# A change to a kernel

A Trainium2 kernel in raw Bass. Each change is traced through the code before it is run; then its result is given, and at the end why.

## The inputs

From the reference program:

~~~python
kernel_name = 'mk_flamingo_gated_d2_seqx_r8_c36bc8'
~~~

The reference program's inputs, by name, type and shape:

~~~text
x: float32 [8, 56, 128]
ctx_1024: float32 [8, 1500, 128]
g_xattn: float32 [2]
g_ffn: float32 [2]
L0_xattn_Wq: float32 [128, 128]
L0_xattn_bq: float32 [128]
L0_xattn_Wk: float32 [128, 128]
L0_xattn_bk: float32 [128]
L0_xattn_Wv: float32 [128, 128]
L0_xattn_bv: float32 [128]
L0_xattn_Wo: float32 [128, 128]
L0_xattn_bo: float32 [128]
L0_ffn_Wr: float32 [128, 8]
L0_ffn_W1: float32 [8, 128, 512]
L0_ffn_b1: float32 [8, 512]
L0_ffn_W2: float32 [8, 512, 128]
L0_ffn_b2: float32 [8, 128]
L1_xattn_Wk: float32 [128, 128]
L1_xattn_Wv: float32 [128, 128]
L1_xattn_bv: float32 [128]
L1_xattn_Wq: float32 [128, 128]
L1_xattn_bq: float32 [128]
L1_xattn_Wo: float32 [128, 128]
L1_xattn_bo: float32 [128]
L1_ffn_w1: float32 [512, 128]
L1_ffn_conv_w: float32 [512, 1, 3]
L1_ffn_conv_b: float32 [512]
L1_ffn_w2: float32 [128, 512]
~~~

## The kernel

This version passes the check below. Parts that the changes do not touch are left out, as marked.

~~~python
import concourse.bass as bass
from concourse import mybir
from contextlib import ExitStack
NB, SQ, D = 8, 56, 128
SK = 1500
NTOK = NB * SQ
H, DH = 16, 8
KT, NT = 125, 12
CH, NCH = 500, 3
TPC = NT // NCH
HQ = H * SQ
QG, GC = 4, 224
RT = HQ // 128
VG, VC = 6, 168
OC = 2 * VC
DEN = 24
TT, NTT = 112, 4
E, F, FC = 8, 512, 4
SP1 = SQ + 2
LAG = 4
MAGIC = 12582912.0
EARLY = {}
LATE = {}
def _offsets(table, parts):
    at = 0
    for name, n in parts:
        table[name] = (at, n)
        at += n
    return at
EARLY_N = _offsets(EARLY, [("ident", 128), ("sel", 128), ("sel2", 128), ("mask", H), ("first", E), ("wq", D), ("wk", D),
                           ("wv", D), ("bq", 1), ("bk", 1), ("bv", 1), ("bo", 1), ("gates", 4)])
LATE_N = _offsets(LATE, [("wo", D), ("woslot", 6 * D), ("wr", E), ("wq1", D), ("wk1", D), ("wv1", D),
                         ("wo1", D), ("bq1", 1), ("bv1", 1), ("bo1", 1), ("convw", FC * 3), ("convb", FC),
                         ("b1", E * FC), ("b2", D), ("fw1", F), ("fw2", F)])
def flamingo_kernel(nc, x_d, ctx_d, early_d, late_d, w1_d, w2_d, out_d):
    fp32, f32r, bf16 = mybir.dt.float32, mybir.dt.float32r, mybir.dt.bfloat16
    ALU, ACT, AX = mybir.AluOpType, mybir.ActivationFunctionType, mybir.AxisListType
    with ExitStack() as ctx:
        def sb(name, shape, dt=fp32):
            return ctx.enter_context(nc.sbuf_tensor(name, shape, dt))
        sems = {}
        def sem(name):
            if name not in sems:
                sems[name] = ctx.enter_context(nc.semaphore(name))
            return sems[name]
        early = sb("early", [128, EARLY_N])
        late = sb("late", [128, LATE_N])
        def ea(name):
            a, n = EARLY[name]
            return early[:, a:a + n]
        def la(name):
            a, n = LATE[name]
            return late[:, a:a + n]
        ident = ea("ident")
        ctx_nat = sb("ctx_nat", [128, 2, NT * D])
# ... lines 56 to 69 left out
        o_cur = sb("o_cur", [128, 2, OC])
        w1_sb = sb("w1_sb", [128, E * F])
        x_tok = sb("x_tok", [TT, NTT, D])
        xn = sb("xn", [TT, NTT, D])
# ... lines 74 to 91 left out
        with ExitStack() as layer0:
            sb0 = lambda name, shape: layer0.enter_context(nc.sbuf_tensor(name, shape, f32r))
            k_hi = sb0("k_hi", [128, 2, SK])
            k_lo = sb0("k_lo", [128, 2, SK])
            k_st = sb0("k_st", [128, 2, QG, SK])
        ctxT_1 = sb("ctxT_1", [128, 2, SK])
        ctx_late = sb("ctx_late", [128, NB // 2 - 1, 2, NT * D])
        with ExitStack() as experts:
            sbe = lambda name, shape: experts.enter_context(nc.sbuf_tensor(name, shape, f32r))
            w2_lo = sbe("w2_lo", [128, 3, F])
            h_hi = sbe("h_hi", [128, LAG + 1, NTOK])
            h_lo = sbe("h_lo", [128, LAG + 1, NTOK])
        ctxT_2 = sb("ctxT_2", [128, 2, SK])
        three = lambda a: a[:, :, :].rearrange("p a c -> p (a c)")[:, 0:3 * F].rearrange("p (a c) -> p a c", a=3)
        w1_hi, w1_lo, w2_hi = three(qd_hi), three(qd_lo), three(q_st)
        x_hi, x_lo = q_hi, q_lo
        y_T = q_f
        w2_sb = v_aug[:, :, :, :, :].rearrange("p a t g c -> p (a t g c)")[:, 0:E * F]
        hid = [probs[:, 0:2, :].rearrange("p a c -> p (a c)"),
               o_all[:, :, :].rearrange("p b c -> p (b c)")[:, 0:FC * NTOK]]
        v_flat = v_aug[:, :, :, :, :].rearrange("p a t g c -> p (a t g c)")
        p_row = v_flat[:, 0:SK]
        p_T = v_flat[:, 1536:3072]
        ctx_pair = [ctx_nat[:, :, :]] + [ctx_late[:, i, :, :] for i in range(NB // 2 - 1)]
        ctxT_pair = [ctx_T[:, :, :], ctxT_1[:, :, :], ctxT_2[:, :, :], ctx_T[:, :, :]]
        qt_pad = hid[1][:, 0:NB * 64].rearrange("p (b q) -> p b q", q=64)
        chosen_y = hid[1][:, 0:NTOK]
        chosen_sb = hid[1][:, NTOK:3 * NTOK].rearrange("p (a c) -> p a c", a=2)
        h_f = hid[0].rearrange("p (a c) -> p a c", a=4)
        qp_T = hid[0][:, 0:NTOK]
        c_nat = hid[0][:, 448:576]
        c_T = hid[0][:, 576:1024].rearrange("p (b q) -> p b q", q=SQ)
        v1_T = hid[0][:, 1024:1472]
        hconv = w1_sb[:, 0:FC * NB * SP1].rearrange("p (c b s) -> p c b s", c=FC, b=NB)
        ps = [ctx.enter_context(nc.psum_tensor(f"bank{i}", [128, 512], fp32)) for i in range(4, 8)]
        ps_all = ctx.enter_context(nc.psum_tensor("banks", [128, 4, 512], fp32))
        bank = [ps_all[:, i, :] for i in range(4)] + [p[:, :] for p in ps]
        SBANK, OBANK, MBANK = 4, 6, 7
        bank_bf = [b.bitcast(bf16) for b in bank]
        xq_view = ctx_nat[0:TT, 0, 0:NTT * D // 2].bitcast(bf16).rearrange("p (k d) -> p k d", k=NTT)
        xqT_view = ctx_nat[:, 0, 512:512 + NTOK // 2].bitcast(bf16)
        hq_view = ctx_T[0:TT, 0, 0:NTT * F // 2].bitcast(bf16)
        hqT_view = ctx_T[:, 1, 0:FC * NTOK // 2].bitcast(bf16)
        hq_f32 = w1_sb[0:TT, FC * NB * SP1:FC * NB * SP1 + NTT * F].rearrange("p (k f) -> p k f", k=NTT)
        x_v = x_d.rearrange("(k p) d -> p k d", p=TT)
        out_v = out_d.rearrange("(k p) d -> p k d", p=TT)
        ctx_v = ctx_d.rearrange("b (p t) d -> b p (t d)", t=NT)
        w1_v = w1_d.rearrange("e d f -> d e f")
        w2_v = w2_d.rearrange("e (c p) d -> p e c d", p=128)
        PIECES = [("T", 0), ("K", 0), ("V", 0), ("T", 1), ("K", 1), ("V", 1), ("T", 2), ("K", 2), ("V", 2)]
        PER_T = [2, 2, 3, 2, 2, 3, 2, 2, 3]
        FIRST = [sum(PER_T[:t]) for t in range(len(PER_T))]
        SROWS = RT * NCH
        FIRST_PIECES = {-2: [("T", 0), ("T", 1), ("T", 2), ("K", 0), ("K", 1), ("K", 2)],
                        -1: [("T", 0), ("T", 1), ("T", 2), ("V", 0), ("V", 1), ("V", 2), ("K", 0), ("K", 1), ("K", 2)]}
        def pieces(b):
            return FIRST_PIECES[b] if isinstance(b, int) and b < 0 else PIECES
        def piece_bank(b, kind, j):
            if isinstance(b, int) and b < 0:
                return pieces(b).index((kind, j)) % 4
            return MBANK
        def steps(eng, body, queries=lambda: None):
            queries()
            body(-1, 0, False, False, True)
            body(-1, 1, False, True, True)
            body(0, 0, True, True, True)
            body(0, 1, True, True, True)
            with eng.Fori(1, NB // 2 - 1) as r:
                body(r, 0, True, True, True)
                body(r, 1, True, True, True)
            body(NB // 2 - 1, 0, True, True, False)
            body(NB // 2 - 1, 1, True, False, False)
        def act_rounds(n):
            return n % 4 != 0
        def piece1_bank(n):
            return n % 4 if n < 18 else 6 + n % 2
        def wait(eng, s, n):
            if isinstance(n, int) and n <= 0:
                return
            eng.wait_ge(s, n)
        block = ctx.enter_context(nc.Block())
        @block.sync
        def _(sp):
            sp.dma_start(x_tok[:, :, :], x_v).then_inc(sem("x_loaded"), 16)
            sp.dma_start(early[:, :], early_d).then_inc(sem("early_loaded"), 16)
            for n in range(2):
                sp.dma_start(ctx_nat[0:KT, n, :], ctx_v[n, :, :]).then_inc(sem(f"ctx_loaded{n}"), 16)
            sp.wait_ge(sem("ones"), 1)
            n = 2 * QG * SK // KT
            sp.dma_start(k_st[96:97, :, :, :].bitcast(fp32).rearrange("p a g (t k) -> p (a g t) k", k=KT), ones[0:n, 0:KT])\
                .then_inc(sem("k_ones"), 16)
            def body(r, par, attn, rows, keys):
                b = 2 * r + par
                o = 1 - par
                n = b + 4 if isinstance(b, int) else 3 * (NB // 2) + par - (NB // 2 + 2) * r
                load = keys and (not isinstance(b, int) or b + 4 < NB)
                if rows:
                    wait(sp, sem("st_done"), NT * b)
                    sp.wait_ge(sem("k_lo_done"), NCH * (b + 2))
                    for g in range(QG):
                        for blk, part in enumerate((k_hi, k_hi, k_lo)):
                            sp.dma_start(k_st[32 * blk:32 * blk + 32, o, g, :].bitcast(fp32),
                                         part[32 * g:32 * g + 32, o, :].bitcast(fp32)).then_inc(sem(f"k_stacked{o}"), 16)
                if rows:
                    sp.wait_ge(sem("qd_done"), b + 2)
                    for g in range(QG):
                        for blk, part in enumerate((qd_hi, qd_lo, qd_hi)):
                            if load and (g, blk) == (QG - 1, 2):
                                sp.wait_ge(sem("t_done"), NCH * (b + 3))
                            sp.dma_start(q_st[32 * blk:32 * blk + 32, o, GC * g:GC * g + GC].bitcast(fp32),
                                         part[32 * g:32 * g + 32, o, GC * g:GC * g + GC].bitcast(fp32))\
                                .then_inc(sem(f"q_stacked{o}"), 16)
                if load:
                    if not rows:
                        sp.wait_ge(sem("t_done"), NCH * (b + 3))
                    sp.dma_start(ctx_nat[0:KT, par, :], ctx_v[n, :, :]).then_inc(sem(f"ctx_loaded{par}"), 16)
                if rows:
                    sp.wait_ge(sem("negrow_done"), b + 2)
                    sp.dma_start(q_st[96:97, o, :].bitcast(fp32).rearrange("a (m c) -> a m c", m=RT),
                                 negrow[:, :].bitcast(fp32)).then_inc(sem(f"q_stacked{o}"), 16)
            steps(sp, body)
            sp.wait_ge(sem("pv_done"), NT * NB)
            sp.dma_start(w2_sb.rearrange("p (e c d) -> p e c d", e=E, c=FC), w2_v).then_inc(sem("w2_loaded"), 16)
            sp.wait_ge(sem("st_done"), NT * NB)
            for p in range(1, NB // 2):
                for bb in range(2):
                    sp.dma_start(ctx_pair[p][0:KT, bb, :], ctx_v[2 * p + bb, :, :]).then_inc(sem(f"pair_loaded{p}"), 16)
            sp.wait_ge(sem("x4_done"), NTT)
            sp.dma_start(out_v, x_tok[:, :, :]).then_inc(sem("stored"), 16)
            sp.wait_ge(sem("stored"), 16)
        @block.tensor
        def _(pe):
            mm, tp = nc.tensor.matmul, nc.tensor.transpose
            def transpose_x(name):
                pe.wait_ge(sem(f"{name}_xn"), 1)
                for k in range(NTT):
                    last = tp(bank[MBANK][:, TT * k:TT * k + TT], xn[:, k, :], ident[0:TT, 0:TT])
                last.then_inc(sem(f"{name}_xnT"), 1)
            def back_to_tokens(name, src):
                pe.wait_ge(sem(f"{name}_y"), 1)
                for k in range(NTT):
                    last = tp(bank[MBANK][0:TT, D * k:D * k + D], src[:, TT * k:TT * k + TT], ident)
                last.then_inc(sem(f"{name}_yT"), 1)
            pe.wait_ge(sem("early_loaded"), 16)
            def queries():
                transpose_x("ln0")
                pe.wait_ge(sem("ln0_xT"), 1)
                mm(bank[OBANK][:, 0:NTOK], ea("wq"), x_T[:, :], start=True, stop=True).then_inc(sem("q_mm"), 1)
            def piece(b, r, par, kind, j, rows, keys):
# ... lines 241 to 244 left out
                held = {(-1, "T", 0): ("k_lo_done", 2), (-1, "T", 1): ("k_lo_done", 3), (-1, "V", 1): ("ctx_T_done", 4),
                        (-1, "V", 2): ("ctx_T_done", 5), (-1, "K", 0): ("ctx_T_done", 6), (-1, "K", 1): ("v_done", 1),
                        (-1, "K", 2): ("v_done", 2)}.get((b, kind, j) if early_step else None)
                if held:
                    pe.wait_ge(sem(held[0]), held[1])
                if kind == "T" and keys:
                    if j == 0:
                        pe.wait_ge(sem(f"ctx_loaded{par}"), 16 * (rn + 1))
                        if not early_step:
                            wait(pe, sem("recip_done"), b - 1)
                    if not early_step:
                        wait(pe, sem("v_done"), NCH * (b + 1) + j)
                    for i in range(TPC):
# ... lines 258 to 264 left out
                if kind == "V" and rows:
                    if keys and not early_step:
                        pe.wait_ge(sem("k_lo_done"), NCH * n + j + 1)
                    elif not keys:
                        wait(pe, sem("v_done"), NCH * (b + 1) + j)
                        if j == 0:
# ... lines 271 to 275 left out
            def values(b, par, t):
# ... lines 277 to 283 left out
                for tile, g, j, at in work:
                    second = int(g >= 4)
                    last = mm(bank[OBANK][32 * j:32 * j + 32, VC * second:VC * second + VC], v_aug[0:KT, par, tile, g, :],
                              probs[0:KT, tile % 3, at:at + VC], start=(t == 0 and not second), stop=(t == NT - 1),
                              skip_group_check=True)
                last.then_inc(sem("pv_done"), 1)
            def denominators(b, par):
                pe.wait_ge(sem("o_done"), b + 1)
                mm(bank[MBANK][:, 0:VC], ea("sel"), o_cur[:, par, 0:VC], start=True, stop=True)
                mm(bank[MBANK][:, VC:OC], ea("sel2"), o_cur[:, par, VC:OC], start=True, stop=True)\
                    .then_inc(sem("den_mm"), 1)
            def body(r, par, attn, rows, keys):
                b = 2 * r + par
                o, ro = 1 - par, r + par
                later = attn and not (isinstance(b, int) and b == 0)
                for t in range(NT):
                    rows_t = iter(range(FIRST[t], FIRST[t] + PER_T[t]) if rows and t < len(PER_T) else ())
                    def row_chunk():
                        u = next(rows_t, None)
                        if u is None:
                            return
                        c, m = u // NCH, u % NCH
                        if u == 0:
                            pe.wait_ge(sem("k_hi_done"), NCH * (b + 2))
                            pe.wait_ge(sem("qd_done"), b + 2)
                            wait(pe, sem("negrow_done"), b + 1)
                        wait(pe, sem("row_done"), SROWS * (b + 1) + u - 1)
                        mm(bank[SBANK + u % 2][:, 0:CH], qd_hi[:, o, 128 * c:128 * c + 128],
                           k_hi[:, o, CH * m:CH * m + CH], start=True, stop=True).then_inc(sem("row_mm"), 1)
                    if attn:
                        if t == 0:
                            if isinstance(b, int) and b == 0:
                                pe.wait_ge(sem("k_ones"), 16)
                                pe.wait_ge(sem("v_done"), NCH)
                                pe.wait_ge(sem("k_lo_done"), 2 * NCH)
                            pe.wait_ge(sem(f"k_stacked{par}"), 16 * 12 * (r + 1))
                            pe.wait_ge(sem(f"q_stacked{par}"), 16 * 13 * (r + 1))
                        wait(pe, sem("exp_done"), NT * b + t - 1)
                        for g in range(QG):
                            last = mm(bank[2 * (t % 2) + g // 2][0:KT, GC * (g % 2):GC * (g % 2) + GC],
                                      k_st[0:97, par, g, KT * t:KT * t + KT], q_st[0:97, par, GC * g:GC * g + GC],
                                      start=True, stop=True)
                        last.then_inc(sem("st_done"), 1)
                    row_chunk()
                    if attn and t >= 1:
                        values(b, par, t - 1)
                    elif later:
                        values(b - 1, o, NT - 1)
                    row_chunk()
                    if t < len(pieces(b)):
                        piece(b, r, par, *pieces(b)[t], rows, keys)
                    row_chunk()
                    if rows and t == 9:
                        pe.wait_ge(sem("max_done"), b + 2)
                        tp(bank[SBANK][0:RT, 0:128], negmax[:, :], ident).then_inc(sem("max_T"), 1)
                    if later and t == 10:
                        if rows:
                            pe.wait_ge(sem("v_done"), NCH * (b + 2))
                        else:
                            pe.wait_ge(sem("recip_done"), b - 1)
                        denominators(b - 1, o)
# ... lines 345 to 383 left out
            def up(n):
                e, c = n // FC, n % FC
                if n >= 4:
                    pe.wait_ge(sem("gelu_done"), n - 3)
                if c == 0:
                    pe.wait_ge(sem("w1_parts"), e + 1)
                bk = bank[n % 4][:, 0:NTOK]
                hi, lo = (w[:, e % 3, 128 * c:128 * c + 128] for w in (w1_hi, w1_lo))
                mm(bk, hi, x_hi[:, :], start=True, stop=False)
                mm(bk, hi, x_lo[:, :], start=False, stop=False)
                mm(bk, lo, x_hi[:, :], start=False, stop=True).then_inc(sem("up_mm"), 1)
            def down(n):
                e, c = n // FC, n % FC
                pe.wait_ge(sem("h_parts"), n + 1)
                if c == 0:
                    pe.wait_ge(sem("w2_parts"), e + 1)
                    if e == 1:
                        pe.wait_ge(sem("acc_b2"), 1)
# ... lines 402 to 408 left out
                bk = bank[4 + e % 2][:, 0:NTOK]
                hi, lo = (w[:, e % 3, D * c:D * c + D] for w in (w2_hi, w2_lo))
                mm(bk, hi, h_hi[:, n % (LAG + 1), :], start=(c == 0), stop=False)
                mm(bk, hi, h_lo[:, n % (LAG + 1), :], start=False, stop=False)
                mm(bk, lo, h_hi[:, n % (LAG + 1), :], start=False, stop=(c == FC - 1)).then_inc(sem("down_mm"), 1)
            pe.wait_ge(sem("ctx1_T"), 12)
            pe.wait_ge(sem("ln1_parts"), 1)
# ... lines 416 to 450 left out
            def transpose_c(p):
                if p == 0:
                    pe.wait_ge(sem("ctx1_T"), 24)
                if p >= 2:
                    pe.wait_ge(sem("c_T"), p - 1)
                pe.wait_ge(sem("c_nat"), p + 1)
                tp(bank[6 + p % 2][:, 0:128], c_nat, ident).then_inc(sem("c_tp"), 1)
# ... lines 458 to 509 left out
            def hidden_transposes(k):
                pe.wait_ge(sem("hq_done"), k + 1)
                for c in range(FC):
                    last = tp(bank_bf[k][:, TT * c:TT * c + TT], hq_view[:, F * k + 128 * c:F * k + 128 * c + 128],
                              ident_bf[0:TT, 0:TT])
                last.then_inc(sem("hq_tp"), 1)
# ... lines 516 to 525 left out
        def _(act):
            A = nc.scalar.activation
            act.wait_ge(sem("early_loaded"), 16)
            A(tgate[:, :], ea("gates"), ACT.Tanh).then_inc(sem("tgate"), 1)
            def queries():
                act.wait_ge(sem("ln0_xnT"), 1)
                A(x_T[:, :], bank[MBANK][:, 0:NTOK], ACT.Copy).then_inc(sem("ln0_xT"), 1)
            def piece(b, r, par, kind, j, rows, keys):
# ... lines 534 to 539 left out
                if kind == "K" and keys:
                    act.wait_ge(sem("k_mm"), NCH * n + j + 1)
                    if j == 0:
                        if not isinstance(b, int) or b >= 0:
                            act.wait_ge(sem(f"k_stacked{par}"), 16 * 12 * (r + 1))
                            act.wait_ge(sem("row_mm"), SROWS * (b + 1))
# ... lines 546 to 556 left out
            def body(r, par, attn, rows, keys):
                b = 2 * r + par
                for t in range(NT):
                    if attn:
                        act.wait_ge(sem("st_done"), NT * b + t + 1)
                        wait(act, sem("pv_done"), NT * b + t - 2 + t % 2)
                        A(probs[0:KT, t % 3, :].rearrange("p (a c) -> p a c", a=2),
                          ps_all[0:KT, 2 * (t % 2):2 * (t % 2) + 2, 0:2 * GC], ACT.Exp).then_inc(sem("exp_done"), 1)
                    if t < len(pieces(b)):
                        piece(b, r, par, *pieces(b)[t], rows, keys)
                    if rows and t == 9:
                        act.wait_ge(sem("max_T"), b + 2)
                        if not isinstance(b, int) or b >= 0:
                            act.wait_ge(sem(f"q_stacked{par}"), 16 * 13 * (r + 1))
                        A(negrow[:, :], bank[SBANK][0:RT, 0:128], ACT.Copy).then_inc(sem("negrow_done"), 1)
            steps(act, body, queries)
            def evac_ctx(first, end):
                for n in range(first, end):
                    act.wait_ge(sem("t1_done"), n + 1)
                    if n == 18:
                        act.wait_ge(sem("s1_mm"), 1)
                    A(ctxT_pair[n // 6][:, n % 6 // NCH, CH * (n % NCH):CH * (n % NCH) + CH],
                      bank[piece1_bank(n)][:, 0:CH], ACT.Copy).then_inc(sem("ctx1_T"), 1)
# ... lines 580 to 589 left out
            def copy_mask(e):
                act.wait_ge(sem("chosen_mm"), e + 1)
                if e >= 2:
                    act.wait_ge(sem("mul_done"), e - 1)
                A(chosen_sb[:, e % 2, :], bank[6 + e % 2][:, 0:NTOK], ACT.Copy).then_inc(sem("chosen_sb"), 1)
            for n in range(E * FC):
                act.wait_ge(sem("up_mm"), n + 1)
                b1 = la("b1")[:, n:n + 1]
                if act_rounds(n):
                    if n > LAG:
                        act.wait_ge(sem("down_mm"), n - LAG)
                    A(h_hi[:, n % (LAG + 1), :], bank[n % 4][:, 0:NTOK], ACT.Gelu, bias=b1).then_inc(sem("h_hi"), 1)
                if n >= 4:
# ... lines 603 to 621 left out
            def pair_exp(p):
                act.wait_ge(sem("max1_done"), p + 1)
                if p >= 1:
                    act.wait_ge(sem("pt_done"), NCH * p)
                A(p_row.rearrange("p (a c) -> p a c", a=NCH), ps_all[:, 0:NCH, 0:CH], ACT.Exp, bias=den1[:, p % 2, 0:1],
                  accum_out=den1[:, p % 2, 1:2]).then_inc(sem("exp1_done"), 1)
            def evac_c(p):
                act.wait_ge(sem("c_tp"), p + 1)
                A(c_T[:, 2 * p:2 * p + 2, :], bank[6 + p % 2][:, 0:128].rearrange("p (b q) -> p b q", b=2)[:, :, 0:SQ], ACT.Copy)\
                    .then_inc(sem("c_T"), 1)
# ... lines 632 to 653 left out
            def silu(c):
                act.wait_ge(sem("conv_done"), c + 1)
                A(hid[1][:, NTOK * c:NTOK * c + NTOK], hid[0][:, NTOK * c:NTOK * c + NTOK], ACT.Silu).then_inc(sem("silu_done"), 1)
# ... lines 657 to 668 left out
                act.wait_ge(sem("hq_tp"), k + 1)
                A(hqT_view[:, FC * TT * k:FC * TT * (k + 1)], bank_bf[k][:, 0:FC * TT], ACT.Copy).then_inc(sem("hq_T"), 1)
        @block.vector
        def _(dve):
            V = nc.vector
            chain = [0]
            def link(ins):
                chain[0] += 1
                ins.then_inc(sem("dve_chain"), 1)
                dve.wait_ge(sem("dve_chain"), chain[0])
            def layernorm(name):
                for k in range(NTT):
                    last = V.bn_stats(stats[:, k, :], x_tok[:, k, :])
                link(last)
                for k in range(NTT):
                    last = V.bn_aggr(meanvar[:, k, :], stats[:, k, :])
                last.then_inc(sem(f"{name}_var"), 1)
                dve.wait_ge(sem(f"{name}_rstd"), 1)
                for k in range(NTT):
                    last = V.tensor_scalar(xn[:, k, :], x_tok[:, k, :], meanvar[:, k, 0:1], rstd[:, k:k + 1],
                                           ALU.subtract, ALU.mult)
                last.then_inc(sem(f"{name}_xn"), 1)
            dve.wait_ge(sem("x_loaded"), 16)
            layernorm("ln0")
            for par in range(2):
                V.memset(v_aug[:, par, :, VG - 1, DH:DEN], 0.0)
                last = V.memset(v_aug[:, par, :, :, DEN:32], 0.0)
            link(last)
            for par in range(2):
                last = V.memset(v_aug[:, par, :, :, DEN], 1.0)
            last.then_inc(sem("v_const"), 1)
            dve.wait_ge(sem("early_loaded"), 16)
            def queries():
                dve.wait_ge(sem("q_mm"), 1)
                link(V.tensor_scalar(q_f[:, :], bank[OBANK][:, 0:NTOK], ea("bq"), float(DH) ** -0.5, ALU.add, ALU.mult))
                link(V.tensor_copy(q_hi[:, :], q_f[:, :]))
                V.tensor_tensor(q_lo[:, :], q_f[:, :], q_hi[:, :].bitcast(fp32), ALU.subtract).then_inc(sem("q_parts"), 1)
            def out_to_sbuf(b, par):
                dve.wait_ge(sem("pv_done"), NT * (b + 1))
                m = bank[OBANK]
                V.tensor_copy(o_cur[:, par, :], m[:, 0:OC]).then_inc(sem("o_done"), 1)
            def normalise(b, par):
                dve.wait_ge(sem("den_mm"), b + 1)
                m = bank[MBANK]
                V.reciprocal(recip[:, :], m[:, 0:OC]).then_inc(sem("recip_done"), 1)
                dve.wait_ge(sem("recip_done"), b + 1)
                V.tensor_tensor(o_all[:, b, :], o_cur[:, par, :], recip[:, :], ALU.mult).then_inc(sem("norm_done"), 1)
            def body(r, par, attn, rows, keys):
                b = 2 * r + par
                later = attn and not (isinstance(b, int) and b == 0)
                for t in range(NT):
                    if rows and t < len(PER_T):
                        for u in range(FIRST[t], FIRST[t] + PER_T[t]):
                            dve.wait_ge(sem("row_mm"), SROWS * (b + 1) + u + 1)
                            V.tensor_reduce(rowmax[:, u:u + 1], bank[SBANK + u % 2][:, 0:CH], AX.X, ALU.max)\
                                .then_inc(sem("row_done"), 1)
                            if later and u == 0:
                                out_to_sbuf(b - 1, 1 - par)
                    if later and not rows and t == 1:
                        out_to_sbuf(b - 1, 1 - par)
                    if t < len(pieces(b)):
                        kind, j = pieces(b)[t]
                        if kind == "K" and keys:
                            dve.wait_ge(sem("k_hi_done"), NCH * (b + 2) + j + 1)
                            V.scalar_tensor_tensor(k_lo[:, par, CH * j:CH * j + CH], bank[piece_bank(b, kind, j)][:, 0:CH], ea("bk"),
                                                   k_hi[:, par, CH * j:CH * j + CH].bitcast(fp32), ALU.add, ALU.subtract)\
                                .then_inc(sem("k_lo_done"), 1)
                    if rows and t == len(PER_T) - 1:
                        dve.wait_ge(sem("row_done"), SROWS * (b + 2))
                        V.tensor_reduce(negmax[:, :], rowmax[:, :].rearrange("p (c m) -> p c m", m=NCH), AX.X, ALU.max,
                                        negate=True).then_inc(sem("max_done"), 1)
                if later:
                    normalise(b - 1, 1 - par)
            steps(dve, body, queries)
            out_to_sbuf(NB - 1, 1)
            normalise(NB - 1, 1)
            def add_back(name, gate):
                dve.wait_ge(sem(f"{name}_yT"), 1)
                for k in range(NTT):
                    last = V.scalar_tensor_tensor(x_tok[:, k, :], bank[MBANK][0:TT, D * k:D * k + D], tgate[0:TT, gate:gate + 1],
                                                  x_tok[:, k, :], ALU.mult, ALU.add)
                link(last)
            dve.wait_ge(sem("tgate"), 1)
            add_back("att0", 0)
            layernorm("ln1")
            dve.wait_ge(sem("ln1_xT"), 1)
            dve.wait_ge(sem("ln1_hi"), 1)
            V.tensor_tensor(x_lo[:, :], x_T[:, :], x_hi[:, :].bitcast(fp32), ALU.subtract).then_inc(sem("ln1_parts"), 1)
            dve.wait_ge(sem("logits"), 1)
            lg = bank[6][0:TT, 0:NTT * E].rearrange("p (k e) -> p k e", e=E)
            bc = lambda a: a.unsqueeze(2).to_broadcast([TT, NTT, E])
            link(V.tensor_reduce(small[:, 0, :], lg, AX.X, ALU.max))
            V.tensor_tensor(rt[:, 0, :, :], lg, bc(small[:, 0, :]), ALU.subtract).then_inc(sem("rel_logits"), 1)
            dve.wait_ge(sem("rel_logits"), 1)
            link(V.tensor_scalar(rt[:, 2, :, :], rt[:, 0, :, :], 0.0, None, ALU.is_ge))
            link(V.tensor_tensor(rt[:, 2, :, :], rt[:, 2, :, :],
                                 ea("first")[0:TT, :].unsqueeze(1).to_broadcast([TT, NTT, E]), ALU.mult))
            link(V.tensor_reduce(small[:, 1, :], rt[:, 2, :, :], AX.X, ALU.max))
            V.tensor_tensor(rt[:, 2, :, :], rt[:, 2, :, :], bc(small[:, 1, :]), ALU.is_equal).then_inc(sem("chosen"), 1)
            def split_hidden(n):
                if not act_rounds(n):
                    if n > LAG:
                        dve.wait_ge(sem("down_mm"), n - LAG)
                    dve.wait_ge(sem("gelu_done"), n + 1)
                    link(V.tensor_copy(h_hi[:, n % (LAG + 1), :], h_f[:, n % 4, :]))
                else:
                    dve.wait_ge(sem("gelu_done"), n + 1)
                V.tensor_tensor(h_lo[:, n % (LAG + 1), :], h_f[:, n % 4, :], h_hi[:, n % (LAG + 1), :].bitcast(fp32), ALU.subtract)\
                    .then_inc(sem("h_parts"), 1)
            def split_hiddens(first, end):
                for n in range(first, end):
                    split_hidden(n)
            def mix(e):
                dve.wait_ge(sem("down_mm"), FC * (e + 1))
                dve.wait_ge(sem("chosen_sb"), e + 1)
                V.tensor_tensor(chosen_y, bank[4 + e % 2][:, 0:NTOK], chosen_sb[:, e % 2, :], ALU.mult)\
                    .then_inc(sem("mul_done"), 1)
                dve.wait_ge(sem("mul_done"), e + 1)
                last = V.tensor_tensor(y_T[:, :], y_T[:, :], chosen_y, ALU.add)
                if e == E - 1:
                    last.then_inc(sem("moe_y"), 1)
                else:
                    link(last)
            split_hiddens(0, 5)
            dve.wait_ge(sem("b2_mm"), 1)
            V.tensor_copy(y_T[:, :], bank[5][:, 0:NTOK]).then_inc(sem("acc_b2"), 1)
            dve.wait_ge(sem("acc_b2"), 1)
            def ternary(i, name, q):
                link(V.tensor_scalar(la(name), la(name), wsc[:, 6 + i:7 + i], MAGIC, ALU.mult, ALU.add))
                link(V.tensor_scalar(la(name), la(name), MAGIC, 1.0, ALU.subtract, ALU.min))
                V.tensor_scalar(q[:, :], la(name), -1.0, None, ALU.max).then_inc(sem(f"{name}_q"), 1)
            split_hiddens(5, 9)
            mix(0)
            for i, name in enumerate(("fw1", "fw2")):
                V.tensor_reduce(wsc[:, i:i + 1], la(name), AX.X, ALU.add, apply_absolute_value=True)\
                    .then_inc(sem("w_abs"), 1)
            V.tensor_copy(ident_bf[:, :], ident).then_inc(sem("ident_bf"), 1)
            split_hiddens(9, 13)
            mix(1)
            dve.wait_ge(sem("w_mean"), 1)
            link(V.tensor_scalar(wsc[:, 4:6], wsc[:, 2:4], 1.0 / (D * F), 1e-5, ALU.mult, ALU.max))
            link(V.reciprocal(wsc[:, 6:8], wsc[:, 4:6]))
            split_hiddens(13, 17)
            mix(2)
            ternary(0, "fw1", fw1_q)
            split_hiddens(17, 21)
            mix(3)
            ternary(1, "fw2", fw2_q)
            for e in range(4, E):
                split_hiddens(FC * e + LAG + 1, min(FC * e + LAG + 5, FC * E))
                mix(e)
            dve.wait_ge(sem("exp_logits"), 1)
            link(V.tensor_reduce(small[:, 2, :], rt[:, 1, :, :], AX.X, ALU.add))
            link(V.reciprocal(small[:, 3, :], small[:, 2, :]))
            link(V.tensor_scalar(small[:, 4, :], small[:, 3, :], tgate[0:TT, 2:3], None, ALU.mult))
            dve.wait_ge(sem("moe_yT"), 1)
            for k in range(NTT):
                last = V.scalar_tensor_tensor(x_tok[:, k, :], bank[MBANK][0:TT, D * k:D * k + D], small[:, 4, k:k + 1],
                                              x_tok[:, k, :], ALU.mult, ALU.add)
            link(last)
            layernorm("ln2")
            for p in range(NB // 2 + 1):
                if p < NB // 2:
                    dve.wait_ge(sem("s1_mm"), p + 1)
                    V.tensor_reduce(den1[:, p % 2, 0:1], ps_all[:, 0:NCH, 0:CH], AX.XY, ALU.max, negate=True)\
                        .then_inc(sem("max1_done"), 1)
                if p >= 1:
                    den = den1[:, (p - 1) % 2, :]
                    dve.wait_ge(sem("exp1_done"), p)
                    link(V.reciprocal(den[:, 2:3], den[:, 1:2]))
                    dve.wait_ge(sem("pv1_done"), p)
                    V.tensor_scalar(c_nat, bank[5][:, 0:D], den[:, 2:3], None, ALU.mult).then_inc(sem("c_nat"), 1)
            add_back("att1", 1)
            layernorm("ln3")
            dve.wait_ge(sem("ln3_xn"), 1)
            link(V.tensor_reduce(small[:, 5, :], xn[:, :, :], AX.X, ALU.max, apply_absolute_value=True))
            link(V.tensor_scalar(small[:, 5, :], small[:, 5, :], 1e-5, None, ALU.max))
            link(V.reciprocal(small[:, 6, :], small[:, 5, :]))
            link(V.tensor_scalar(small[:, 6, :], small[:, 6, :], 127.0, None, ALU.mult))
            for k in range(NTT):
                last = V.tensor_scalar(xn[:, k, :], xn[:, k, :], small[:, 6, k:k + 1], MAGIC, ALU.mult, ALU.add)
            link(last)
            xn_flat = xn[:, :, :].rearrange("p k d -> p (k d)")
            link(V.tensor_scalar(xn_flat, xn_flat, MAGIC, 127.0, ALU.subtract, ALU.min))
            V.tensor_scalar(xq_view.rearrange("p k d -> p (k d)"), xn_flat, -128.0, None, ALU.max).then_inc(sem("xq_done"), 1)
            dve.wait_ge(sem("xq_done"), 1)
            link(V.tensor_scalar(small[:, 7, :], small[:, 5, :], wsc[0:TT, 4:5], 1.0 / 127.0, ALU.mult, ALU.mult))
            for k in range(NTT):
                last = V.tensor_scalar(xn[:, k, 0:TT], ident[0:TT, 0:TT], small[:, 7, k:k + 1], None, ALU.mult)
            last.then_inc(sem("xs_diag"), 1)
            dve.wait_ge(sem("xs_row"), 1)
            dve.wait_ge(sem("conv_edges"), 1)
            x_row = x_T[:, :].rearrange("p (b s) -> p b s", b=NB)
            cw, cb = la("convw"), la("convb")
            for c in range(FC):
                dve.wait_ge(sem("h1_mm"), c + 1)
                V.tensor_tensor(hconv[:, c, :, 1:1 + SQ], bank[4 + c][:, 0:NTOK].rearrange("p (b s) -> p b s", b=NB),
                                x_row, ALU.mult).then_inc(sem("h1_read"), 1)
            for c in range(FC):
                y = hid[0][:, NTOK * c:NTOK * c + NTOK].rearrange("p (b s) -> p b s", b=NB)
                dve.wait_ge(sem("tap0"), c + 1)
                link(V.scalar_tensor_tensor(y, hconv[:, c, :, 1:1 + SQ], cw[:, 3 * c + 1:3 * c + 2], y, ALU.mult, ALU.add))
                V.scalar_tensor_tensor(y, hconv[:, c, :, 2:2 + SQ], cw[:, 3 * c + 2:3 * c + 3], y, ALU.mult, ALU.add)\
                    .then_inc(sem("conv_done"), 1)
            for k in range(NTT):
                dve.wait_ge(sem("h_tok"), k + 1)
                last = V.tensor_reduce(small[:, 5, k:k + 1], bank[4 + k][0:TT, :], AX.X, ALU.max, apply_absolute_value=True)
            link(last)
            link(V.tensor_scalar(small[:, 5, :], small[:, 5, :], 1e-5, None, ALU.max))
            link(V.reciprocal(small[:, 6, :], small[:, 5, :]))
            V.tensor_scalar(small[:, 6, :], small[:, 6, :], 127.0, None, ALU.mult).then_inc(sem("h_scale"), 1)
            link(V.tensor_scalar(small[:, 7, :], small[:, 5, :], wsc[0:TT, 5:6], 1.0 / 127.0, ALU.mult, ALU.mult))
            link(V.tensor_scalar(small[:, 7, :], small[:, 7, :], tgate[0:TT, 3:4], None, ALU.mult))
            for k in range(NTT):
                dve.wait_ge(sem("h_round"), k + 1)
                link(V.tensor_scalar(hq_f32[:, k, :], hq_f32[:, k, :], MAGIC, 127.0, ALU.subtract, ALU.min))
                V.tensor_scalar(hq_view[:, F * k:F * k + F], hq_f32[:, k, :], -128.0, None, ALU.max).then_inc(sem("hq_done"), 1)
            for k in range(NTT):
                dve.wait_ge(sem("y2_mm"), k + 1)
                V.scalar_tensor_tensor(x_tok[:, k, :], bank[4 + k][0:TT, 0:D], small[:, 7, k:k + 1],
                                       x_tok[:, k, :], ALU.mult, ALU.add).then_inc(sem("x4_done"), 1)
        @block.gpsimd
        def _(pool):
            G = nc.gpsimd
            G.memset(minus_half[:, :], -0.5).then_inc(sem("minus_half"), 1)
            pool.wait_ge(sem("minus_half"), 1)
            def rsqrt(name):
                pool.wait_ge(sem(f"{name}_var"), 1)
                G.tensor_scalar(rstd[:, :], meanvar[:, :, 1], 1e-5, None, ALU.add).then_inc(sem(f"{name}_eps"), 1)
                pool.wait_ge(sem(f"{name}_eps"), 1)
                G.tensor_tensor(rstd[:, :], rstd[:, :], minus_half[:, :], ALU.pow).then_inc(sem(f"{name}_rstd"), 1)
            G.memset(ones[:, :], 1.0).then_inc(sem("ones"), 1)
            G.memset(magic[:, :], MAGIC).then_inc(sem("magic"), 1)
            rsqrt("ln0")
            mask = ea("mask").unsqueeze(2).to_broadcast([128, H, SQ])
            pool.wait_ge(sem("early_loaded"), 16)
            pool.wait_ge(sem("q_parts"), 1)
            def body(r, par, attn, rows, keys):
                b = 2 * r + par
                o = 1 - par
                if keys:
                    if not isinstance(b, int) or b >= 0:
                        pool.wait_ge(sem("row_mm"), SROWS * (b + 1))
                        pool.wait_ge(sem(f"q_stacked{par}"), 16 * 13 * (r + 1))
                    for k, (dst, src) in enumerate(((qd_hi, q_hi), (qd_lo, q_lo))):
                        s = src[:, :].bitcast(fp32).rearrange("p (b q) -> p b q", b=NB)[:, b + 2, :]
                        last = G.tensor_tensor(dst[:, par, :].rearrange("p (h q) -> p h q", h=H),
                                               s.unsqueeze(1).to_broadcast([128, H, SQ]), mask, ALU.mult)
                    last.then_inc(sem("qd_done"), 1)
            def body_and_weights(r, par, attn, rows, keys):
                body(r, par, attn, rows, keys)
                if isinstance(r, int) and (r, par) == (0, 0):
                    pool.dma_start(late[:, :], late_d).then_inc(sem("late_loaded"), 16)
                if isinstance(r, int) and (r, par) == (0, 1):
                    pool.dma_start(w1_sb[:, :].rearrange("p (e f) -> p e f", e=E), w1_v).then_inc(sem("w1_loaded"), 16)
            steps(pool, body_and_weights)
            pool.wait_ge(sem("w1_loaded"), 16)
            pool.wait_ge(sem("q_stacked1"), 16 * 13 * NB // 2)
            pool.wait_ge(sem("st_done"), NT * NB)
            pool.wait_ge(sem("row_mm"), SROWS * NB)
            G.tensor_copy(pick[:, :], ident[0:E, 0:E])
            def split(e, src, hi, lo, name, used):
                if e >= 3:
                    pool.wait_ge(sem(used), FC * (e - 2))
                w = src[:, F * e:F * e + F]
                G.tensor_scalar(hi[:, e % 3, :], w, 1.0, None, ALU.mult).then_inc(sem(name + "_hi"), 1)
                pool.wait_ge(sem(name + "_hi"), e + 1)
                G.tensor_tensor(lo[:, e % 3, :], w, hi[:, e % 3, :].bitcast(fp32), ALU.subtract).then_inc(sem(name), 1)
            def split_w1(e):
                split(e, w1_sb[:, :], w1_hi, w1_lo, "w1_parts", "up_mm")
            def split_w2(e):
                split(e, w2_sb, w2_hi, w2_lo, "w2_parts", "down_mm")
            for e in range(3):
                split_w1(e)
            pool.wait_ge(sem("w2_loaded"), 16)
            split_w2(0)
            rsqrt("ln1")
            split_w2(1)
            split_w2(2)
            for e in range(3, E):
                split_w1(e)
                if e == 4:
                    pool.wait_ge(sem("w_abs"), 2)
                    G.partition_all_reduce(wsc[:, 2:4], wsc[:, 0:2], 128, bass.bass_isa.ReduceOp.add).then_inc(sem("w_mean"), 1)
                split_w2(e)
            pool.wait_ge(sem("up_mm"), FC * E)
            G.memset(hconv[:, :, :, 0], 0.0)
            G.memset(hconv[:, :, :, SP1 - 1], 0.0).then_inc(sem("conv_edges"), 1)
            pool.wait_ge(sem("moe_y"), 1)
            G.memset(qt_pad, 0.0).then_inc(sem("qt_zero"), 1)
            rsqrt("ln2")
            rsqrt("ln3")
def kernel(**inputs):
    import numpy as np
    import concourse.bacc as bacc
    from concourse.bass_utils import run_bass_kernel_spmd as run
    a = {k: np.asarray(v) for k, v in inputs.items()}
    f4 = np.float32
    def pack(table, n, parts):
        out = np.zeros((128, n), f4)
        for name, arr in parts.items():
            at, w = table[name]
            out[:arr.shape[0], at:at + w] = arr
        return out
    col = lambda v: v.reshape(128, 1)
    heads = np.arange(128) // DH
    sel = np.zeros((128, 128), f4)
    for j in range(4):
        sel[32 * j + DEN, 32 * j:32 * j + 32] = 1
    sel2 = sel + np.roll(sel, 64, axis=0)
    wo = a["L0_xattn_Wo"]
    slots = np.zeros((6, 128, D), f4)
    for h in range(H):
        g, i = h // 3, h % 3
        slot = 5 if h == H - 1 else 3 * (g // 4) + i
        for row in ([32 * g + DH * i] if g < 4 else [32 * (g - 4) + DH * i, 32 * (g - 2) + DH * i]):
            slots[slot, row:row + DH] = wo[DH * h:DH * h + DH]
    gates = np.broadcast_to(np.concatenate([a["g_xattn"], a["g_ffn"]])[None], (128, 4))
    early = pack(EARLY, EARLY_N, {
        "ident": np.eye(128, dtype=f4), "sel": sel, "sel2": sel2, "mask": (heads[:, None] == np.arange(H)[None]).astype(f4),
        "first": np.broadcast_to(np.arange(E, 0, -1, dtype=f4)[None], (128, E)),
        "wq": a["L0_xattn_Wq"], "wk": a["L0_xattn_Wk"], "wv": a["L0_xattn_Wv"],
        "bq": col(a["L0_xattn_bq"]), "bk": col(a["L0_xattn_bk"]), "bv": col(a["L0_xattn_bv"]),
        "bo": col(a["L0_xattn_bo"]), "gates": gates})
    late = pack(LATE, LATE_N, {
        "wo": wo, "woslot": slots.transpose(1, 0, 2).reshape(128, 6 * D), "wr": a["L0_ffn_Wr"],
        "wq1": a["L1_xattn_Wq"].T, "wk1": a["L1_xattn_Wk"], "wv1": a["L1_xattn_Wv"].T, "wo1": a["L1_xattn_Wo"].T,
        "bq1": col(a["L1_xattn_bq"]), "bv1": col(a["L1_xattn_bv"]), "bo1": col(a["L1_xattn_bo"]),
        "convw": a["L1_ffn_conv_w"].reshape(FC, 128, 3).transpose(1, 0, 2).reshape(128, FC * 3),
        "convb": a["L1_ffn_conv_b"].reshape(FC, 128).T,
        "b1": a["L0_ffn_b1"].reshape(E * FC, 128).T, "b2": a["L0_ffn_b2"],
        "fw1": a["L1_ffn_w1"].T,
        "fw2": a["L1_ffn_w2"].reshape(D, FC, 128).transpose(2, 1, 0).reshape(128, F)})
    arrays = {"x_in": a["x"].reshape(NTOK, D), "ctx_in": a["ctx_1024"], "early_in": early, "late_in": late,
              "w1_in": a["L0_ffn_W1"], "w2_in": a["L0_ffn_W2"]}
    arrays = {k: np.ascontiguousarray(v) for k, v in arrays.items()}
    nc = bacc.Bacc("TRN2", target_bir_lowering=False, num_devices=1)
    args = [nc.dram_tensor(k, v.shape, mybir.dt.from_np(v.dtype), kind="ExternalInput").ap() for k, v in arrays.items()]
    out = nc.dram_tensor("x_out", (NTOK, D), mybir.dt.float32, kind="ExternalOutput").ap()
    flamingo_kernel(nc, *args, out)
    r = run(nc, [arrays], core_ids=[0])
    return r.results[0]["x_out"].reshape(NB, SQ, D)
~~~

## The check

Each version is built for the chip and then run in the instruction-level simulator with its race detector on. The run must end, and the outputs must be finite and agree with the reference within bounds. A version can fail by a data race, a semaphore race, a deadlock, NaN or inf, wrong values, a read of memory that it has not written, or a refusal by the build. The simulator fills memory that was never written with NaN and refuses most reads of bytes that still belong to an earlier tile.

## Change 1, to the kernel above

~~~diff
--- before.py
+++ after.py
@@ -163,6 +163,8 @@
             body(NB // 2 - 1, 1, True, False, False)
         def act_rounds(n):
             return n % 4 != 0
+        def dve_rounds(name, e):
+            return name == "w1_parts" or e < 3
         def piece1_bank(n):
             return n % 4 if n < 18 else 6 + n % 2
         def wait(eng, s, n):
@@ -741,6 +743,14 @@
                     normalise(b - 1, 1 - par)
             steps(dve, body, queries)
             out_to_sbuf(NB - 1, 1)
+            def round_weights(e, src, hi, name, used):
+                if e >= 3:
+                    dve.wait_ge(sem(used), FC * (e - 2))
+                V.tensor_copy(hi[:, e % 3, :], src[:, F * e:F * e + F]).then_inc(sem(name + "_hi"), 1)
+            dve.wait_ge(sem("w1_loaded"), 16)
+            dve.wait_ge(sem("q_stacked1"), 16 * 13 * NB // 2)
+            for e in range(3):
+                round_weights(e, w1_sb[:, :], w1_hi, "w1_parts", "up_mm")
             normalise(NB - 1, 1)
             def add_back(name, gate):
                 dve.wait_ge(sem(f"{name}_yT"), 1)
@@ -748,6 +758,9 @@
                     last = V.scalar_tensor_tensor(x_tok[:, k, :], bank[MBANK][0:TT, D * k:D * k + D], tgate[0:TT, gate:gate + 1],
                                                   x_tok[:, k, :], ALU.mult, ALU.add)
                 link(last)
+            dve.wait_ge(sem("w2_loaded"), 16)
+            for e in range(3):
+                round_weights(e, w2_sb, w2_hi, "w2_parts", "down_mm")
             dve.wait_ge(sem("tgate"), 1)
             add_back("att0", 0)
             layernorm("ln1")
@@ -798,24 +811,30 @@
                 link(V.tensor_scalar(la(name), la(name), MAGIC, 1.0, ALU.subtract, ALU.min))
                 V.tensor_scalar(q[:, :], la(name), -1.0, None, ALU.max).then_inc(sem(f"{name}_q"), 1)
             split_hiddens(5, 9)
+            round_weights(3, w1_sb[:, :], w1_hi, "w1_parts", "up_mm")
             mix(0)
             for i, name in enumerate(("fw1", "fw2")):
                 V.tensor_reduce(wsc[:, i:i + 1], la(name), AX.X, ALU.add, apply_absolute_value=True)\
                     .then_inc(sem("w_abs"), 1)
             V.tensor_copy(ident_bf[:, :], ident).then_inc(sem("ident_bf"), 1)
             split_hiddens(9, 13)
+            round_weights(4, w1_sb[:, :], w1_hi, "w1_parts", "up_mm")
             mix(1)
             dve.wait_ge(sem("w_mean"), 1)
             link(V.tensor_scalar(wsc[:, 4:6], wsc[:, 2:4], 1.0 / (D * F), 1e-5, ALU.mult, ALU.max))
             link(V.reciprocal(wsc[:, 6:8], wsc[:, 4:6]))
             split_hiddens(13, 17)
+            round_weights(5, w1_sb[:, :], w1_hi, "w1_parts", "up_mm")
             mix(2)
             ternary(0, "fw1", fw1_q)
             split_hiddens(17, 21)
+            round_weights(6, w1_sb[:, :], w1_hi, "w1_parts", "up_mm")
             mix(3)
             ternary(1, "fw2", fw2_q)
             for e in range(4, E):
                 split_hiddens(FC * e + LAG + 1, min(FC * e + LAG + 5, FC * E))
+                if e + 3 < E:
+                    round_weights(e + 3, w1_sb[:, :], w1_hi, "w1_parts", "up_mm")
                 mix(e)
             dve.wait_ge(sem("exp_logits"), 1)
             link(V.tensor_reduce(small[:, 2, :], rt[:, 1, :, :], AX.X, ALU.add))
@@ -931,7 +950,8 @@
                 if e >= 3:
                     pool.wait_ge(sem(used), FC * (e - 2))
                 w = src[:, F * e:F * e + F]
-                G.tensor_scalar(hi[:, e % 3, :], w, 1.0, None, ALU.mult).then_inc(sem(name + "_hi"), 1)
+                if not dve_rounds(name, e):
+                    G.tensor_copy(hi[:, e % 3, :], w).then_inc(sem(name + "_hi"), 1)
                 pool.wait_ge(sem(name + "_hi"), e + 1)
                 G.tensor_tensor(lo[:, e % 3, :], w, hi[:, e % 3, :].bitcast(fp32), ALU.subtract).then_inc(sem(name), 1)
             def split_w1(e):
~~~

### Trace

1. Hunks in order.
 (a) `dve_rounds(name, e)`: true for every `"w1_parts"`, and for `"w2_parts"` when e < 3.
 (b) After `out_to_sbuf(NB - 1, 1)`, DVE waits `w1_loaded` and `q_stacked1` ≥ 832, then rounds w1 experts 0..2 into `w1_hi` (alias of `qd_hi`), incrementing `w1_parts_hi`.
 (c) Before the `tgate` wait, DVE waits `w2_loaded` and rounds w2 experts 0..2 into `w2_hi` (alias of `q_st`), incrementing `w2_parts_hi`.
 (d) DVE rounds w1 experts 3..6 before mix(0)..mix(3), and expert e+3 inside the e loop.
 (e) Pool `split` skips its rounding where DVE does it. Elsewhere `tensor_copy` replaces `tensor_scalar` by 1.0.

2. Counts for hunks (a), (d) and (e). DVE rounds w1 at 0, 1, 2, then 3, 4, 5, 6. In the loop `for e in range(4, E)`, e=4 gives 7, and e=5 gives 8, which fails `e + 3 < E`. That makes eight increments of `w1_parts_hi`, none from Pool. Pool waits for 1..8, so each wait has its increment. For w2, DVE gives 1..3 and Pool gives 4..8.

3. Can two engines incrementing `w2_parts_hi` let a wait pass early? Pool waits ≥ 1, ≥ 2, ≥ 3 in `split_w2(0..2)` while only DVE has incremented. Pool's first own increment comes in `split_w2(3)`, after `pool.wait_ge(sem(name + "_hi"), e + 1)` with e=2 has seen 3. Thus all DVE increments precede it. No wait is met by an alternative set of increments.

4. The new DVE write to `qd_hi`. Pool used to wait also for `st_done` ≥ 96 and `row_mm` ≥ SROWS*NB; DVE's new code names neither. Can a reader of `qd_hi` still be active? Two kinds of reader are printed: PE row matmuls, and SP's stacking DMAs. For the matmuls, DVE's own row loop waits `row_mm` ≥ `SROWS * (b + 1) + u + 1`. SROWS = 7*3 = 21; the last rows body is b=6, u=20, so the wait is 168 = SROWS*NB. That closes the matmuls.

5. The DMAs. Bodies with par=0 and rows (r=0..3) stack into o=1, giving 4*13*16 = 832 on `q_stacked1`, which DVE waits for in full. Those into o=0 come from (-1,1), (0,1), (1,1), (2,1), again 832 in all. PE waits for that at body (3,0), before its scores. DVE waited `pv_done` ≥ 96 in `out_to_sbuf(7, 1)`, and those PE products follow that wait on PE. The Trainium skill says matmuls start and complete in program order, so the o=0 DMAs have landed too. The waits dropped in the move are covered.

6. The earlier writer of `qd_hi` is Pool's masked multiply, last for b=5. PE waits `qd_done` ≥ 8 at b=6 before its row matmuls, and DVE is behind `row_mm`. The write-after-write is ordered through PE. `qd_lo` is still written only by Pool, after its own four waits.

7. `w2_hi` over `q_st`. `q_st` is read by the score matmuls, all before `pv_done` 96 on PE, and written by stacking and negrow DMAs, all counted in the 13. The source `w2_sb` is loaded by SP only after `pv_done` ≥ NT*NB, and DVE waits `w2_loaded`. DVE's early memsets into `v_aug` are far upstream of that load. Closed by those waits.

8. Slot reuse for e ≥ 3. Take e=3, slot 0: DVE waits `up_mm` ≥ 4. PE's matmuls for expert 0 read `w1_hi` slot 0 and are done. Could Pool still be reading that slot for the subtraction of expert 0? PE's up(0) waits `w1_parts` ≥ 1, which Pool raises on completing that subtraction, so Pool's read precedes `up_mm`. e=7 waits 20, which covers experts 0..4, and slot 1 held expert 4. The relation holds at both ends. Pool still waits `up_mm` before overwriting `w1_lo`.

9. Deadlock is the main suspicion: up(4e) now depends on DVE's place in its own stream. For e=3, up(12) needs `w1_parts` 4, hence DVE through split_hidden(8). That needs `gelu_done` 9 (up(8)) and `down_mm` ≥ 4 (down(3)). Both fall before up(12) if PE runs up to LAG=4 units ahead of down; the loop itself is not printed. DVE also passes `b2_mm` there, as it already did before split_hidden(5).

10. For e=4, up(16) needs splits through 12 and mix(0): `gelu_done` 13 from up(12), `down_mm` 8 for split 12, `down_mm` 4 and `chosen_sb` 1 for the mix. All belong to earlier units. For e=5, up(20) needs split 16, mix(1) and `w_mean`. Pool raises `w_mean` in iteration 4 after `split_w1(4)`, whose rounding DVE issues before mix(1). `w_abs` comes after mix(0), earlier still. Thus the Pool–DVE pair does not close a cycle.

11. Pool between these: `split_w2(3)` needs `down_mm` ≥ 4, and `split_w1(4)` needs DVE's fifth rounding. For e=7, up(28) needs split 24 (up(24), whose weights came from rounding 6) and mix(3) with `down_mm` 16. Each dependency points at an earlier n. The place where PE issues `chosen_mm` lies in left-out lines of `down`. mix(e-4) wants mask e-4, three or more experts behind up(4e), so slack is wide, though the printed lines cannot prove that part.

12. The start: DVE waits `w1_loaded` (Pool DMA at (0,1)) and `q_stacked1` (SP) before `normalise`. Neither depends on `normalise`. `w2_loaded` depends only on `pv_done`. Pool's `rsqrt("ln1")` sits between `split_w2(0)` and `split_w2(1)` and waits for `ln1_var`, which DVE reaches after all three w2 roundings without needing Pool. No cycle.

13. Later reuse of the sources. `w1_sb` is overwritten by `hconv` memsets once Pool has passed `w1_parts_hi` ≥ 8 and `up_mm` ≥ 32, so DVE's reads are over. `p_row`, over `w2_sb`, is written after `max1_done`, raised much later on DVE itself.

14. Operands and values. `V.tensor_copy` from fp32 to an f32r tile is already the form of `q_hi`, so the rounding is a known one. On Pool, does `G.tensor_copy` round to f32r as the multiply by 1.0 did? The Trainium skill does not say. It lists `tensor_copy` among Pool's operations, and the output dtype is the same. If it kept extra bits, `lo` would only be formed from what was stored. Both operands are in SBUF with 128 partitions starting at 0. The `link` counter is untouched, as `round_weights` does not use it.

15. Weighing. No fault follows from the printed lines. The riskiest new access is DVE's write of `qd_hi` without Pool's explicit waits, closed by `dve.wait_ge(sem("row_mm"), SROWS * (b + 1) + u + 1)`, `pv_done` and `q_stacked1`. The residual doubt is the unseen PE and ACT order around the masks, and Pool's copy to f32r. The forecast is a pass.

Verdict before the run: it passes the check (chance of passing: 89 in 100).

### Result

The version passed the check.

## Why change 1 passed

A near version deadlocked:

~~~text
DeadlockException: Deadlock detected!
simulate(): machine quiescent with 49 timeline(s) still parked — deadlock:
  core 0 I-1988: parked on SemWait { wait: SyncWait { sync_type: semaphore, id: 147, ant_name: Some("ln1_xn"), wait_mode: sem_ge_imm, wait_value: Some(1), wait_reg: None }, receive_overhead_ns: 29 }
  core 0 I-297: parked on SemWait { wait: SyncWait { sync_type: semaphore, id: 120, ant_name: Some("x4_done"), wait_mode: sem_ge_imm, wait_value: Some(4), wait_reg: None }, receive_overhead_ns: 0 }
[cut]
~~~

From that version to this one:

~~~diff
--- before.py
+++ after.py
@@ -743,4 +743,5 @@
                     normalise(b - 1, 1 - par)
             steps(dve, body, queries)
+            out_to_sbuf(NB - 1, 1)
             def round_weights(e, src, hi, name, used):
                 if e >= 3:
@@ -751,5 +752,4 @@
             for e in range(3):
                 round_weights(e, w1_sb[:, :], w1_hi, "w1_parts", "up_mm")
-            out_to_sbuf(NB - 1, 1)
             normalise(NB - 1, 1)
             def add_back(name, gate):
@@ -759,4 +759,7 @@
                                                   x_tok[:, k, :], ALU.mult, ALU.add)
                 link(last)
+            dve.wait_ge(sem("w2_loaded"), 16)
+            for e in range(3):
+                round_weights(e, w2_sb, w2_hi, "w2_parts", "down_mm")
             dve.wait_ge(sem("tgate"), 1)
             add_back("att0", 0)
@@ -765,7 +768,4 @@
             dve.wait_ge(sem("ln1_hi"), 1)
             V.tensor_tensor(x_lo[:, :], x_T[:, :], x_hi[:, :].bitcast(fp32), ALU.subtract).then_inc(sem("ln1_parts"), 1)
-            dve.wait_ge(sem("w2_loaded"), 16)
-            for e in range(3):
-                round_weights(e, w2_sb, w2_hi, "w2_parts", "down_mm")
             dve.wait_ge(sem("logits"), 1)
             lg = bank[6][0:TT, 0:NTT * E].rearrange("p (k e) -> p k e", e=E)
~~~

The order could most easily break between DVE and Pool at `layernorm("ln1")`. Pool runs `split_w2(0)` before `rsqrt("ln1")`, and `split_w2(0)` now waits `w2_parts_hi` ≥ 1, which only DVE raises for e < 3. Inside `layernorm`, DVE waits `ln1_rstd`, which only that `rsqrt` raises. The passing version puts `dve.wait_ge(sem("w2_loaded"), 16)` and the three w2 roundings ahead of `layernorm("ln1")`, so Pool is always released.

The near version has them after the write of `x_lo`. There DVE stops at `ln1_rstd` and Pool at `w2_parts_hi`, so the cycle closes on every schedule. `ln1_xn` is raised only after `ln1_rstd`. Hence the message's wait on `ln1_xn` ≥ 1 (likely PE's `transpose_x`) and SP's wait on `x4_done` ≥ 4. The list is cut, so the DVE–Pool pair itself comes from the code.

In the kernel before the change, Pool's own `G.tensor_scalar` raised `w2_parts_hi`, so no such cycle existed. The deciding rule comes from the code: each engine stops at an unmet wait in its own stream. The move of `out_to_sbuf` does not make this deadlock; its effect alone was not run.

The trace in hindsight. The forecast was right. Step 12 decided it: `rsqrt("ln1")` waits for `ln1_var`, "which DVE reaches after all three w2 roundings". The near version reverses exactly that order. 

Recounted: 21 row chunks per body and 168 in all, 4·13·16 = 832, eight w1 roundings, and `up_mm` ≥ 20 for expert 7 all hold.

Steps 9 and 11 rested on left-out lines (PE's up/down loop, and where `chosen_mm` is raised). Step 14 left Pool's copy to f32r open. The pass settles steps 9 and 11 for the simulator; of Pool's copy it shows only that the outputs agree with the reference within bounds. What the chip does with that Pool copy was not run.

To carry over. When work is moved from one engine to another that already trades semaphores with it, list both engines' waits in program order. Check that the moved increment comes before any wait whose release the first engine issues only after consuming that increment.
